# A change to a kernel

A Trainium2 kernel in raw Bass. Each change is traced through the code before it is run; then its result is given, and at the end why.

## The inputs

From the reference program:

~~~python
kernel_name = 'mk_seq_postln_d1_jaxref_r4_d1c03f'
~~~

The reference program's inputs, by name, type and shape:

~~~text
L0_attn_hidden_state: float32 [2, 1024, 512]
L0_attn_Wq: float32 [512, 512]
L0_attn_bq: float32 [512]
L0_attn_Wk: float32 [512, 128]
L0_attn_bk: float32 [128]
L0_attn_Wv: float32 [512, 128]
L0_attn_bv: float32 [128]
L0_attn_Wo: float32 [512, 512]
L0_attn_bo: float32 [512]
L0_ffn_gate_w: float32 [32, 512]
L0_ffn_w_gate_up: float32 [32, 512, 704]
L0_ffn_w_down: float32 [32, 352, 512]
L0_ffn_ws_gate_up: float32 [512, 1408]
L0_ffn_ws_down: float32 [704, 512]
~~~

## The kernel

This version passes the check below. Parts that the changes do not touch are left out, as marked.

~~~python
from contextlib import ExitStack
import concourse.bass as bass
from concourse import mybir
F32 = mybir.dt.float32
BF16 = mybir.dt.bfloat16
I32 = mybir.dt.int32
U32 = mybir.dt.uint32
ALU = mybir.AluOpType
ACT = mybir.ActivationFunctionType
AX = mybir.AxisListType
P = 128
NB, SEQ, H = 2, 1024, 512
T = NB * SEQ
HC = H // P
NH, NG, HD = 32, 8, 16
REP = NH // NG
KV = NG * HD
UNITS = NB * NG
QT = SEQ // P
BLK = 512
NBLK = T // BLK
BT = BLK // P
TT = T // P
TERMS = [(0, 0), (0, 1), (1, 0), (1, 1), (0, 2), (2, 0)]
KR = HD * len(TERMS)
KM = KR + 3
STEPS = 2 * QT
S_PER_STEP = 2
NS = REP * QT // 2
LEAD = 12
E, K, G, TG = 32, 6, 8, 3
C = 96
SCALE = 16.0
I = 352
FT = [(0, 128), (128, 128), (256, 96)]
SI = 704
SFT = [(n * P, min(P, SI - n * P)) for n in range((SI + P - 1) // P)]
NSF = len(SFT)
SLOT_EXPERTS = 2
FIRST_TABLE_STEP = 4
FP, FR = 2, 4
EPS = 1e-5
ROOM1, ROOM3 = 2048, 256
GR = 4
def build(nc, x, Wq, bq, Wk, bk, Wv, bv, Wo, bo, gate_w, w_gate_up, w_down, ws_gate_up, ws_down, out):
    xf = x.rearrange("b s h -> (b s) h")
    of = out.rearrange("b s h -> (b s) h")
    q_parts = nc.dram_tensor("q_parts", (3, H, T), BF16).ap()
    k_parts = nc.dram_tensor("k_parts", (3, KV, T), BF16).ap()
    o_raw = nc.dram_tensor("o_raw", (UNITS, P, SEQ), F32).ap()
    inv_den = nc.dram_tensor("inv_den", (NB * NH, SEQ), F32).ap()
    x1_rows = nc.dram_tensor("x1_rows", (T, H), F32).ap()
    x1T_blocks = nc.dram_tensor("x1T_blocks", (NBLK, P, HC * BLK), F32).ap()
    total = nc.dram_tensor("total", (T + C, H), F32).ap()
    with ExitStack() as ctx:
        def sb(name, shape, dt, where=ctx):
            return where.enter_context(nc.sbuf_tensor(name, shape, dt))
        def sem(name):
            return ctx.enter_context(nc.semaphore(name))
        pair = [ctx.enter_context(nc.psum_tensor(f"pair{n}", [P, 1024], F32)) for n in range(4)]
        def bank(n):
            return pair[n // 2][:, (n % 2) * 512:(n % 2) * 512 + 512]
        ident = sb("ident", [P, P], F32)
        Wo_sb = sb("Wo_sb", [P, HC, H], F32)
        bo_bc = sb("bo_bc", [P, H], F32)
        gw_rows = sb("gw_rows", [E, H], F32)
        gwT = sb("gwT", [P, HC, E], F32)
        wsgu = sb("wsgu", [P, HC, 2 * SI], F32)
        wsd = sb("wsd", [P, NSF, H], F32)
        eps_col = sb("eps_col", [P, 1], F32)
        den_c = [sb(f"den_c{b}", [P, NH * SEQ // P], F32) for b in range(NB)]
        st1 = ExitStack()
        V_all = sb("V_all", [P, UNITS, QT, 32], F32, st1)
        V_unit = [sb(f"V_unit{k}", [P, QT, 32], F32, st1) for k in range(3)]
        Qa = [sb(f"Qa{k}", [KM, 2, REP, BLK], BF16, st1) for k in range(3)]
        Ka = [sb(f"Ka{k}", [KM, SEQ], BF16, st1) for k in range(3)]
        probs = [sb(f"probs{k}", [P, REP, BLK], F32, st1) for k in range(2)]
        rowmax = [sb(f"rowmax{k}", [P, NS], F32, st1) for k in range(2)]
        max_full = [sb(f"max_full{k}", [NS, P], F32, st1) for k in range(2)]
        max_rest = sb("max_rest", [NS, P], F32, st1)
        max_split = [sb(f"max_split{k}", [NS, 3, P], BF16, st1) for k in range(2)]
        o_sb = [sb(f"o_sb{k}", [P, BLK], F32, st1) for k in range(2)]
        sb("room1", [P, ROOM1], F32, st1)
        Wq_sb = sb("Wq_sb", [P, HC, H], F32, st1)
        Wk_sb = sb("Wk_sb", [P, HC, KV], F32, st1)
        Wv_sb = sb("Wv_sb", [P, HC, KV], F32, st1)
        bias_in = sb("bias_in", [P, HC + 1], F32, st1)
        bias_qk = sb("bias_qk", [P, HC + 1], F32, st1)
        bv_bc = sb("bv_bc", [P, KV], F32, st1)
        x_in = [sb(f"x_in{k}", [P, BT, H], F32, st1) for k in range(2)]
        xT = [sb(f"xT{k}", [P, HC, BLK], F32, st1) for k in range(2)]
        qk_full = [sb(f"qk_full{k}", [P, BLK], F32, st1) for k in range(2)]
        qk_rest = [sb(f"qk_rest{k}", [P, BLK], F32, st1) for k in range(2)]
        qk_split = [sb(f"qk_split{k}", [P, 3, BLK], BF16, st1) for k in range(2)]
        st1.close()
        st2 = ExitStack()
        logits = sb("logits", [P, TT, E], F32, st2)
        masked = sb("masked", [P, TT, E], F32, st2)
        gmax = sb("gmax", [P, TT, G], F32, st2)
        top8 = sb("top8", [P, TT, 8], F32, st2)
        r_gt = sb("r_gt", [P, TT, E], F32, st2)
        r_eq = sb("r_eq", [P, TT, E], F32, st2)
        r_cum = sb("r_cum", [P, TT, E], F32, st2)
        n_gt = sb("n_gt", [P, TT], F32, st2)
        keep_g = sb("keep_g", [P, TT, G], F32, st2)
        sel = sb("sel", [P, TT, E], F32, st2)
        sel_bf = sb("sel_bf", [P, TT, E], BF16, st2)
        seg8 = sb("seg8", [P, TT, G], F32, st2)
        seg16 = sb("seg16", [P, E, TT], F32, st2)
        seg32 = sb("seg32", [P, TT, E], F32, st2)
        zsum = sb("zsum", [P, TT], F32, st2)
        weight = sb("weight", [P, TT, E], F32, st2)
        tile_count = sb("tile_count", [P, E, TT], F32, st2)
        tile_cum = sb("tile_cum", [P, E, TT], F32, st2)
        slot_of = sb("slot_of", [P, E, TT], BF16, st2)
        before = sb("before", [P, P], BF16, st2)
        all_ones = sb("all_ones", [P, P], BF16, st2)
        iota_c = sb("iota_c", [P, TT, C], BF16, st2)
        facts = sb("facts", [P, E, TT, 6], BF16, st2)
        onehot = [sb(f"onehot{k}", [P, TT, C], BF16, st2) for k in range(2)]
        spare_row = sb("spare_row", [C, 1], F32, st2)
        table = sb("table", [C, E, 6], F32, st2)
        slot_w = sb("slot_w", [C, E], F32, st2)
        slot_src = sb("slot_src", [C, E], F32, st2)
        slot_src_i = sb("slot_src_i", [C, E], I32, st2)
        slot_dst_i = sb("slot_dst_i", [C, E], I32, st2)
        src_i = [sb(f"src_i{k}", [C, 1], I32, st2) for k in range(GR)]
        dst_i = [sb(f"dst_i{k}", [C, 1], I32, st2) for k in range(GR)]
        w_col = [sb(f"w_col{k}", [C, 1], F32, st2) for k in range(GR)]
        zero_rows = sb("zero_rows", [C, H], F32, st2)
        st3 = ExitStack()
        pre1 = [sb(f"pre1_{k}", [P, H], F32, st3) for k in range(2)]
        stats1 = [sb(f"stats1_{k}", [P, 6], F32, st3) for k in range(2)]
        mv1 = [sb(f"mv1_{k}", [P, 2], F32, st3) for k in range(2)]
# ... lines 135 to 140 stand in the diff
        x_res = [sb(f"x_res{k}", [P, BT, H], F32, st3) for k in range(2)]
        st3.close()
        st6 = ExitStack()
        wgu = [sb(f"wgu{k}", [P, HC, 2 * I], F32, st6) for k in range(2)]
        wd = [sb(f"wd{k}", [P, len(FT), H], F32, st6) for k in range(2)]
        xg = [sb(f"xg{k}", [C, H], F32, st6) for k in range(GR)]
        xgT = [sb(f"xgT{k}", [P, HC, C], F32, st6) for k in range(2)]
        e_sig = [sb(f"e_sig{k}", [P, len(FT), C], F32, st6) for k in range(2)]
        e_hid = [sb(f"e_hid{k}", [P, len(FT), C], F32, st6) for k in range(2)]
        e_out = [sb(f"e_out{k}", [C, H], F32, st6) for k in range(2)]
        st4 = ExitStack()
        sx = [sb(f"sx{k}", [P, HC, BLK], F32, st4) for k in range(2)]
        sx_rows = sb("sx_rows", [P, BT, H], F32, st4)
        s_sig = [sb(f"s_sig{k}", [P, BLK], F32, st4) for k in range(2)]
        s_hid = sb("s_hid", [P, NSF, BLK], F32, st4)
        s_sum = [sb(f"s_sum{k}", [P, BT, H], F32, st4) for k in range(2)]
        st4.close()
        st7 = ExitStack()
        wgu += [sb(f"wgu{k}", [P, HC, 2 * I], F32, st7) for k in range(2, GR)]
        wd += [sb(f"wd{k}", [P, len(FT), H], F32, st7) for k in range(2, GR)]
        st7.close()
        st5 = ExitStack()
        f_in = [sb(f"f_in{k}", [P, FP, H], F32, st5) for k in range(FR)]
        f_out = [sb(f"f_out{k}", [P, FP, H], F32, st5) for k in range(FR)]
        stats2 = [sb(f"stats2_{k}", [P, FP, 6], F32, st5) for k in range(2)]
        mv2 = [sb(f"mv2_{k}", [P, FP, 2], F32, st5) for k in range(2)]
        std2 = [sb(f"std2_{k}", [P, FP, 1], F32, st5) for k in range(2)]
        inv2 = [sb(f"inv2_{k}", [P, FP, 1], F32, st5) for k in range(2)]
        shift2 = [sb(f"shift2_{k}", [P, FP, 1], F32, st5) for k in range(2)]
        st5.close()
# ... lines 171 to 178 left out
        x_loaded = [sem(f"x_loaded{k}") for k in range(2)]
        x_turned = sem("x_turned")
# ... lines 181 to 194 left out
        gw_ready = sem("gw_ready")
        qk_loaded = [sem(f"qk_loaded{k}") for k in range(3)]
        v_unit_ready = sem("v_unit_ready")
        s_ready = sem("s_ready")
        s_reduced = sem("s_reduced")
        max_turned = sem("max_turned")
        max_kept = sem("max_kept")
        max_step = sem("max_step")
        max_ready = sem("max_ready")
        max_rows = [sem(f"max_rows{k}") for k in range(2)]
        st_ready = sem("st_ready")
        exp_done = sem("exp_done")
        pv_done = sem("pv_done")
        o_copied = sem("o_copied")
        o_stored = [sem(f"o_stored{k}") for k in range(2)]
        den_loaded = sem("den_loaded")
        inv_stored = sem("inv_stored")
        nd_loaded = [sem(f"nd_loaded{k}") for k in range(2)]
        res_loaded = [sem(f"res_loaded{k}") for k in range(2)]
        res_ready = sem("res_ready")
        den_inv = sem("den_inv")
        mix_in = sem("mix_in")
        y_done = sem("y_done")
        pre_done = sem("pre_done")
        stats_done = sem("stats_done")
        mv_done = sem("mv_done")
        std_done = sem("std_done")
        inv_done = sem("inv_done")
# ... lines 223 to 228 stand in the diff
        x1T_stored = [sem(f"x1T_stored{k}") for k in range(2)]
        r_step = sem("r_step")
        r_consts = sem("r_consts")
        rp_step = sem("rp_step")
        r_diff = sem("r_diff")
        r_exp = sem("r_exp")
        sel_ready = sem("sel_ready")
        counts_done = sem("counts_done")
        pos_done = sem("pos_done")
        facts_ready = sem("facts_ready")
        hot_ready = sem("hot_ready")
        table_done = sem("table_done")
        table_kept = sem("table_kept")
        slots_ready = sem("slots_ready")
        sx_loaded = [sem(f"sx_loaded{k}") for k in range(2)]
        sx1_loaded = sem("sx1_loaded")
        s_gate = sem("s_gate")
        s_up = sem("s_up")
        s_silu = sem("s_silu")
        s_hidden = sem("s_hidden")
        s_down = sem("s_down")
        s_added = sem("s_added")
        s_stored = [sem(f"s_stored{k}") for k in range(2)]
        spare_zero = sem("spare_zero")
        spare_stored = sem("spare_stored")
        wgu_loaded = [sem(f"wgu_loaded{k}") for k in range(GR)]
        wd_loaded = [sem(f"wd_loaded{k}") for k in range(GR)]
        src_ready = sem("src_ready")
# ... lines 257 to 266 left out
        f_loaded = [sem(f"f_loaded{k}") for k in range(FR)]
        f_stats = sem("f_stats")
        f_mv = sem("f_mv")
        f_std = sem("f_std")
        f_inv = sem("f_inv")
        f_shift = sem("f_shift")
        f_even = sem("f_even")
        f_odd = sem("f_odd")
        f_stored = [sem(f"f_stored{k}") for k in range(FR)]
        waited = {e.engine: sem(f"waited_{n}") for n, e in (("pool", nc.gpsimd), ("dve", nc.vector), ("sp", nc.sync))}
        def settle(eng):
            eng.sem_inc(waited[eng.engine], 1)
        JOBS = HC + 1
        EARLY = NBLK // NB
        EARLY_TILES = S_PER_STEP * LEAD
        SKIPPED = (NBLK - EARLY) * (2 * JOBS + BT) - EARLY_TILES
        def early_tile(blk, j, a):
            i = (blk - EARLY) * (2 * JOBS + BT) + 2 * j + a - SKIPPED
            return i if i >= 0 else None
        def job_bank(blk, j):
            return bank(2 + j) if blk < EARLY else bank(4 + (JOBS * (blk - EARLY) + j) % 3)
        def project_sync(sp):
            sp.dma_start(x_in[0][:], xf[0:BLK, :].rearrange("(t p) h -> p t h", p=P)).then_inc(x_loaded[0], 16)
            for dst, src in ((Wq_sb, Wq), (Wk_sb, Wk), (Wv_sb, Wv)):
                sp.dma_start(dst[:], src.rearrange("(c p) n -> p c n", p=P)).then_inc(w_loaded, 16)
            with nc.allow_non_contiguous_dma(reason="biases as columns"):
                sp.dma_start(bias_in[:, 0:HC], bq.rearrange("(c p) -> p c", p=P)).then_inc(w_loaded, 16)
                sp.dma_start(bias_in[:, HC:HC + 1], bk.rearrange("(c p) -> p c", p=P)).then_inc(w_loaded, 16)
            sp.dma_start(bv_bc[:], bv.rearrange("(a n) -> a n", a=1).broadcast_to([P, KV])).then_inc(w_loaded, 16)
# ... lines 296 to 306 stand in the diff
                    load_unit(sp, 0, 0)
                for j in range(JOBS):
                    m = JOBS * blk + j
                    sp.wait_ge(part3, m + 1)
                    tok = slice(blk * BLK, (blk + 1) * BLK)
                    dst = q_parts[:, j * P:(j + 1) * P, tok] if j < HC else k_parts[:, :, tok]
                    sp.dma_start(dst.rearrange("s p n -> p s n"), qk_split[m % 2][:]).then_inc(parts_stored[m % 2], 16)
                if blk == EARLY:
                    load_unit(sp, 1, 1)
        def project_pool(pool):
            pool.sem_inc(max_ready, 2)
            nc.gpsimd.memset(ident[:], 0.0).then_inc(pool_step, 1)
            pool.wait_ge(pool_step, 1)
            nc.gpsimd.affine_select(out=ident[:], in_=ident[:], compare_op=ALU.not_equal, fill=1.0, base=0,
                                    pattern=[[-1, P]], channel_multiplier=1).then_inc(consts_made, 1)
            pool.wait_ge(consts_made, 1)
            nc.gpsimd.memset(eps_col[:], EPS).then_inc(consts_made, 1)
            pool.wait_ge(consts_made, 2)
            for k in range(3):
                nc.gpsimd.memset(Ka[k][KR:KM, :], -1.0).then_inc(consts_made, 1)
                pool.wait_ge(consts_made, 3 + k)
            with pool.Fori(0, NB) as i:
                for m in range(2 * JOBS):
                    pool.wait_ge(rest_ready, 2 * JOBS * i + m + 3)
                    settle(pool)
                    nc.gpsimd.tensor_copy(qk_split[m % 2][:, 1, :], qk_rest[m % 2][:]).then_inc(part2, 1)
        def project_tensor(pe):
            pe.wait_ge(consts_made, 5)
            def turn(blk, c):
                k = blk % 2
                if c == 0:
                    pe.wait_ge(x_loaded[k], 16 * (blk // 2) + 16)
                pe.wait_ge(xT_act if c % 2 == 0 else xT_dve, 2 * blk + c // 2 + 1)
                for t in range(BT):
                    last = nc.tensor.transpose(bank(c % 2)[:, t * P:(t + 1) * P], x_in[k][:, t, c * P:(c + 1) * P], ident[:])
                last.then_inc(x_turned, 1)
            def early(blk, j, a):
# ... lines 344 to 350 left out
                if i == NS + 1:
                    nc.tensor.transpose(pair[1][0:NS, 0:P], rowmax[0][:], ident[:]).then_inc(max_turned, 1)
                    pe.wait_ge(max_kept, 1)
                h, qt = n // (QT // 2), n % (QT // 2)
                for half in range(2):
                    last = nc.tensor.matmul(pair[1][:, half * 512:(half + 1) * 512], Qa[0][0:KR, g, h, qt * P:(qt + 1) * P],
                                            Ka[0][0:KR, half * 512:(half + 1) * 512], start=True, stop=True)
                last.then_inc(s_ready, 1)
# ... lines 359 to 361 left out
            for blk in range(NBLK):
# ... lines 363 to 365 left out
                for j in range(JOBS):
                    pe.wait_ge(full_ready, JOBS * blk + j + (1 if blk < EARLY else JOBS - 2))
                    w = Wq_sb[:, :, j * P:(j + 1) * P] if j < HC else Wk_sb[:]
                    for c in range(HC):
                        last = nc.tensor.matmul(job_bank(blk, j), w[:, c, :], xT[k][:, c, :], start=(c == 0), stop=(c == HC - 1))
                        if c == HC // 2 - 1:
                            early(blk, j, 0)
                    last.then_inc(job_done, 1)
                    early(blk, j, 1)
                    if j < HC and blk + 1 < NBLK:
                        turn(blk + 1, j)
                pe.wait_ge(v_kept, blk + 1)
                for t in range(BT):
                    for c in range(HC):
                        last = nc.tensor.matmul(bank(7)[:, t * P:(t + 1) * P], xT[k][:, c, t * P:(t + 1) * P],
                                                Wv_sb[:, c, :], start=(c == 0), stop=(c == HC - 1))
                    if t == BT - 1:
                        last.then_inc(v_done, 1)
                    early(blk, JOBS, t)
        def project_scalar(act):
            act.sem_inc(xT_act, 1)
            act.sem_inc(full_ready, JOBS)
            act.wait_ge(bias_ready, 2)
            def keep(blk, c):
                act.wait_ge(x_turned, HC * blk + c + 1)
                act.wait_ge(v_done, blk + 1)
                nc.scalar.activation(xT[blk % 2][:, c, :], bank(0), ACT.Copy).then_inc(xT_act, 1)
            for c in (0, 2):
                keep(0, c)
            for blk in range(NBLK):
                for j in range(JOBS):
# ... lines 397 to 402 left out
                    if j in (0, 2) and blk + 1 < NBLK:
# ... lines 404 to 406 left out
                    nc.scalar.activation(qk_split[m][:, 0, :], qk_full[m][:], ACT.Copy).then_inc(part1, 1)
        def project_vector(dve):
            dve.sem_inc(xT_dve, 1)
            dve.sem_inc(s_reduced, 2)
            dve.sem_inc(rest_ready, 2)
# ... lines 412 to 415 left out
            dve.sem_inc(v_kept, 1)
            dve.wait_ge(ones_made, 1)
            def keep(blk, c):
                dve.wait_ge(x_turned, HC * blk + c + 1)
                dve.wait_ge(v_done, blk + 1)
                nc.vector.tensor_copy(xT[blk % 2][:, c, :], bank(1)).then_inc(xT_dve, 1)
# ... lines 422 to 429 left out
            for blk in range(NBLK):
                for a in range(2):
                    early(blk, 0, a)
                for j in range(JOBS):
# ... lines 434 to 439 left out
                    if j in (1, 3) and blk + 1 < NBLK:
# ... lines 441 to 452 left out
                nc.vector.tensor_tensor(dst, bank(7).rearrange("p (t g d) -> p t g d", t=BT, g=NG),
# ... lines 454 to 456 left out
            nc.vector.tensor_copy(gwT[:], bank(7)[:, 0:HC * E].rearrange("p (c e) -> p c e", c=HC)).then_inc(gw_ready, 1)
        def known(e, *which):
            return isinstance(e, int) and e in which
        def load_unit(sp, u, buf):
            b, g = u // NG, u % NG
            for s, (kp, qp) in enumerate(TERMS):
                rows = slice(s * HD, (s + 1) * HD)
                for qb in range(2):
                    sp.dma_start(Qa[buf][rows, qb, :, :],
                                 q_parts[qp, bass.ds(g * REP * HD, REP * HD), bass.ds(b * SEQ + qb * BLK, BLK)]
                                 .rearrange("(h d) n -> d h n", h=REP)).then_inc(qk_loaded[buf], 16)
                sp.dma_start(Ka[buf][rows, :], k_parts[kp, bass.ds(g * HD, HD), bass.ds(b * SEQ, SEQ)])\
# ... lines 469 to 477 left out
        def attend_sync(sp):
            for k in range(2):
                sp.wait_ge(parts_stored[k], 16 * (JOBS * NB + 1))
# ... lines 481 to 485 left out
            def store_o(u, qb):
                sp.wait_ge(o_copied, 2 * u + qb + 1)
                sp.dma_start(o_raw[u, :, qb * BLK:(qb + 1) * BLK] if isinstance(u, int) else
                             o_raw[bass.ds(u, 1), :, qb * BLK:(qb + 1) * BLK].rearrange("a p n -> (a p) n"),
# ... lines 490 to 518 left out
        def attend_pool(pool):
# ... lines 520 to 538 left out
            for k in range(2):
                pool.sem_inc(max_rows[k], 48)
            split_max(0, 0)
            pool.wait_ge(v_kept, NBLK + 1)
# ... lines 543 to 577 left out
        def turn_max(pe, g, qb, last=False):
            pe.wait_ge(s_reduced, NS * (g + 1) + (2 if last else 3))
            nc.tensor.transpose(pair[0][0:NS, 0:P], rowmax[qb][:], ident[:]).then_inc(max_turned, 1)
# ... lines 581 to 592 left out
        def attend_tensor(pe):
            pe.wait_ge(v_kept, NBLK + 1)
            pe.wait_ge(gw_loaded, 16)
            for c in range(HC):
                last = nc.tensor.transpose(bank(7)[:, c * E:(c + 1) * E], gw_rows[:, c * P:(c + 1) * P], ident[0:E, 0:E])
            last.then_inc(gw_turned, 1)
            pe.wait_ge(full_ready, JOBS * (NBLK + 1))
            pe.wait_ge(xT_act, 2 * NBLK + 1)
            pe.wait_ge(xT_dve, 2 * NBLK + 1)
            pe.wait_ge(gw_ready, 1)
            def pv(u, s, buf):
# ... lines 604 to 609 left out
                for h in range(REP):
                    last = nc.tensor.matmul(bank(7)[32 * h:32 * h + 32, :], V_unit[buf][:, kt, :],
                                            probs[s % 2][:, h, :], start=(kt == 0), stop=(kt == QT - 1),
                                            tile_position=(0, 32 * h))
                last.then_inc(pv_done, 1)
            def emit(u, buf, round_):
                first = known(u, 0)
                final = known(u, UNITS - 1)
                def st(s, h):
# ... lines 619 to 624 left out
                    mm = nc.tensor.matmul(bank(4 + (buf + n) % 3), Ka[buf][0:KM, kt * P:(kt + 1) * P],
# ... lines 626 to 630 left out
                for s in range(STEPS):
# ... lines 632 to 643 left out
                    if final and s == STEPS // 2 + LEAD - STEPS:
                        turn_max(pe, 2 * u + 1, 1, last=True)
# ... lines 646 to 671 left out
        def attend_scalar(act):
            for qb in range(2):
                act.sem_inc(o_stored[qb], 16)
            def copy_o(u, qb):
                act.wait_ge(pv_done, STEPS * u + QT * (qb + 1))
                act.wait_ge(o_stored[qb], 16 * u + 16)
                nc.scalar.activation(o_sb[qb][:], bank(7), ACT.Copy).then_inc(o_copied, 1)
            def emit(u, buf, _):
                first = known(u, 0)
                for s in range(STEPS):
                    if not (first and s < 2):
                        act.wait_ge(pv_done, STEPS * u + s - 1)
                    for h in range(REP):
                        n = REP * s + h
                        act.wait_ge(st_ready, REP * STEPS * u + n + 1)
                        nc.scalar.activation(probs[s % 2][:, h, :], bank(4 + (buf + n) % 3), ACT.Exp).then_inc(exp_done, 1)
# ... lines 688 to 706 left out
        def load_mix(sp, b, k):
            if b > 0:
                sp.wait_ge(y_done, BT * (NB * (b - 1) + k) + 3 * BT)
            sp.wait_ge(inv_stored, 16 * b + 16)
            for c in range(HC):
                rows = slice(b * NH + 8 * c, b * NH + 8 * c + 8)
                tok = slice(k * BLK, (k + 1) * BLK)
                sp.dma_start(num[k][:, c, :], heads[rows, 0:HD, tok]).then_inc(nd_loaded[k], 16)
                sp.dma_start(inv[k][:, c, :], inv_den[rows, tok].rearrange("h (a n) -> h a n", a=1).broadcast_to([8, HD, BLK]))\
                  .then_inc(nd_loaded[k], 16)
            blk = NB * b + k
            if b > 0:
                sp.wait_ge(pre_done, BT * (NB * (b - 1) + k) + 3 * BT)
            sp.dma_start(x_res[k][:], xf[blk * BLK:(blk + 1) * BLK, :].rearrange("(t p) h -> p t h", p=P))\
              .then_inc(res_loaded[k], 16)
        def mix_sync(sp):
            load_den(sp, 1)
            store_inv(sp, 1)
            for k in range(2):
                load_mix(sp, 1, k)
        ND = 16 * HC * 2
        def mix_piece(pool, b, i):
            k, i = i // (HC + BT), i % (HC + BT)
            if i < HC:
                pool.wait_ge(nd_loaded[k], ND * b + ND)
                nc.gpsimd.tensor_tensor(num[k][:, i, :], num[k][:, i, :], inv[k][:, i, :], ALU.mult).then_inc(mix_in, 1)
            else:
                pool.wait_ge(res_loaded[k], 16 * b + 16)
                pool.wait_ge(w2_loaded, 80)
                nc.gpsimd.tensor_tensor(x_res[k][:, i - HC, :], x_res[k][:, i - HC, :], bo_bc[:], ALU.add).then_inc(res_ready, 1)
        def mix_pool(pool):
            for i in range(2 * (HC + BT)):
# ... lines 739 to 744 stand in the diff
                pe.wait_ge(pre_done, BT * blk + t + 2 * BT - 1)
                for c in range(HC):
                    last = nc.tensor.matmul(bank(t % 2), num[k][:, c, t * P:(t + 1) * P], Wo_sb[:, c, :],
                                            start=(c == 0), stop=(c == HC - 1))
                last.then_inc(y_done, 1)
            def turn_tile(blk, k, t):
                pe.wait_ge(x1_done, BT * blk + t + 1)
                pe.wait_ge(x1T_kept, BT * blk + t + 1)
# ... lines 753 to 766 stand in the diff
                    blk = 2 * b + t // BT
                    if t % BT == 0:
                        pe.wait_ge(mix_in, HC * blk + HC)
                    project_tile(blk, t // BT, t % BT)
                project_next(0)
                project_next(1)
                for t in range(2 * BT):
# ... lines 774 to 782 stand in the diff
            invert_den(dve, 1)
            with dve.Fori(0, NB) as b:
                for k in range(2):
                    blk = 2 * b + k
                    dve.wait_ge(res_ready, BT * blk + BT)
                    dve.wait_ge(x1_stored[k], 16 * b + 16)
                    for t in range(BT):
                        n = BT * blk + t
                        dve.wait_ge(y_done, n + 2 * BT + 1)
                        nc.vector.tensor_tensor(pre1[t % 2][:], bank(t % 2), x_res[k][:, t, :], ALU.add).then_inc(pre_done, 1)
                        dve.wait_ge(pre_done, n + 2 * BT + 1)
                        nc.vector.bn_stats(stats1[t % 2][:], pre1[t % 2][:]).then_inc(stats_done, 1)
                        dve.wait_ge(stats_done, n + 1)
                        settle(dve)
                        nc.vector.bn_aggr(mv1[t % 2][:], stats1[t % 2][:]).then_inc(mv_done, 1)
                        dve.wait_ge(std_done, n + 1)
                        nc.vector.reciprocal(std1[t % 2][:, 1:2], std1[t % 2][:, 0:1]).then_inc(inv_done, 1)
# ... lines 800 to 810 stand in the diff
            act.wait_ge(consts_made, 5)
            with act.Fori(0, NB) as b:
                for k in range(2):
                    blk = 2 * b + k
                    def std(t):
                        n = BT * blk + t
                        act.wait_ge(mv_done, n + 1)
                        nc.scalar.activation(std1[t % 2][:, 0:1], mv1[t % 2][:, 1:2], ACT.Sqrt, bias=eps_col[:],
                                             scale=1.0).then_inc(std_done, 1)
                    def keep(t):
                        n = BT * blk + t
                        act.wait_ge(x1_turned, n + 1)
                        if t == 0:
# ... lines 824 to 834 stand in the diff
                    act.wait_ge(x1T_kept, BT * blk + BT + 2)
                    act.dma_start(x1T_blocks[bass.ds(blk, 1), :, :].rearrange("a p n -> (a p) n"),
                                  x1T[k][:].rearrange("p c n -> p (c n)")).then_inc(x1T_stored[k], 16)
        def route_pool(pool):
            pool.wait_ge(pv_done, STEPS * UNITS)
            pool.wait_ge(mix_in, HC * NBLK)
            nc.gpsimd.memset(seg8[:], 1.0).then_inc(rp_step, 1)
            nc.gpsimd.memset(seg32[:], 1.0).then_inc(rp_step, 1)
            nc.gpsimd.memset(seg16[:], 1.0).then_inc(rp_step, 1)
            nc.gpsimd.memset(all_ones[:], 1.0).then_inc(rp_step, 1)
            pool.wait_ge(rp_step, 4)
            nc.gpsimd.memset(seg8[:, :, 0:1], 0.0).then_inc(r_consts, 1)
            nc.gpsimd.memset(seg32[:, :, 0:1], 0.0).then_inc(r_consts, 1)
            nc.gpsimd.memset(seg16[:, :, 0:1], 0.0).then_inc(r_consts, 1)
            nc.gpsimd.affine_select(out=before[:], in_=all_ones[:], compare_op=ALU.is_gt, fill=0.0, base=0,
                                    pattern=[[1, P]], channel_multiplier=-1).then_inc(r_consts, 1)
            nc.gpsimd.iota(iota_c[:], pattern=[[0, TT], [1, C]], base=0, channel_multiplier=0,
                           allow_small_or_imprecise_dtypes=True).then_inc(r_consts, 1)
            nc.gpsimd.iota(facts[:, :, :, 0:1], pattern=[[0, E], [0, TT], [0, 1]], base=0, channel_multiplier=1,
                           allow_small_or_imprecise_dtypes=True).then_inc(r_consts, 1)
            nc.gpsimd.iota(facts[:, :, :, 1:2], pattern=[[0, E], [1, TT], [0, 1]], base=0, channel_multiplier=0,
                           allow_small_or_imprecise_dtypes=True).then_inc(r_consts, 1)
            nc.gpsimd.memset(facts[:, :, :, 5:6], 1.0).then_inc(r_consts, 1)
            nc.gpsimd.iota(spare_row[:], pattern=[[0, 1]], base=T, channel_multiplier=1,
                           allow_small_or_imprecise_dtypes=True).then_inc(r_consts, 1)
            nc.gpsimd.memset(zero_rows[:], 0.0).then_inc(spare_zero, 1)
            pool.wait_ge(spare_zero, 1)
            pool.dma_start(total[T:T + C, :], zero_rows[:]).then_inc(spare_stored, 16)
        def route_vector(dve):
# ... lines 864 to 870 left out
            def choose(dst, values, width, nth, seg):
                for t in range(TT):
                    last = nc.vector.max(out=top8[:, t, :], in_=values[:, t, :])
                link(last)
# ... lines 875 to 888 left out
            dve.wait_ge(logit_kept, NB + 1)
# ... lines 890 to 915 left out
            cnt = bank(7).rearrange("p (t e) -> p e t", t=TT)
            link(nc.vector.tensor_copy(tile_count[:], cnt))
            link(nc.vector.tensor_tensor_scan(tile_cum[:].rearrange("p e t -> p (e t)"), seg16[:].rearrange("p e t -> p (e t)"),
                                              tile_count[:].rearrange("p e t -> p (e t)"), 0.0, ALU.mult, ALU.add))
            link(nc.vector.tensor_tensor(tile_cum[:], tile_cum[:], tile_count[:], ALU.subtract))
            dve.wait_ge(pos_done, 1)
            link(nc.vector.tensor_tensor(tile_cum[:], bank(6).rearrange("p (t e) -> p e t", t=TT), tile_cum[:], ALU.add))
            link(nc.vector.scalar_tensor_tensor(out=tile_cum[:], in0=tile_cum[:], scalar=1.0,
                                                in1=sel[:].rearrange("p t e -> p e t"), op0=ALU.add, op1=ALU.mult))
            nc.vector.tensor_scalar(slot_of[:], tile_cum[:], -1.0, None, ALU.add).then_inc(facts_ready, 1)
            dve.wait_ge(facts_ready, 1)
        def route_scalar(act):
            shared_silu(act, 0, 0)
            act.wait_ge(r_diff, 1)
            act.wait_ge(r_step, 20)
            nc.scalar.activation(weight[:], masked[:], ACT.Exp).then_inc(r_exp, 1)
        def route_tensor(pe):
            pe.wait_ge(sel_ready, 1)
            chosen = sel_bf[:].rearrange("p t e -> p (t e)")
            nc.tensor.matmul(bank(7), all_ones[:], chosen, start=True, stop=True).then_inc(counts_done, 1)
            nc.tensor.matmul(bank(6), before[:], chosen, start=True, stop=True).then_inc(pos_done, 1)
        def shared_sync(sp):
            def load_T(blk):
                sp.wait_ge(s_up, NSF * blk + 1)
                sp.wait_ge(x1T_stored[blk % 2], 16 * (blk // 2) + 32)
                sp.dma_start(sx[blk % 2][:].rearrange("p c n -> p (c n)"), x1T_blocks[blk]).then_inc(sx_loaded[blk % 2], 16)
            def load_rows(blk):
                sp.wait_ge(s_added, BT * blk + BT)
                sp.dma_start(sx_rows[:], x1_rows[blk * BLK:(blk + 1) * BLK, :].rearrange("(t p) h -> p t h", p=P))\
                  .then_inc(sx1_loaded, 16)
            sp.wait_ge(mix_in, HC * NBLK)
# ... lines 947 to 953 stand in the diff
                sp.wait_ge(x1T_stored[k], 16 * (NB + 1))
            load_rows(0)
            for e in range(2):
                load_wgu(sp, e, e)
                load_wd(sp, e, e)
            for blk in range(1, NBLK):
                if blk > 1:
                    load_T(blk)
                load_rows(blk)
        def shared_tensor(pe):
            pe.wait_ge(x1T_kept, TT + 2)
            pe.wait_ge(pre_done, TT + 2 * BT)
            def gate_up(blk, f):
                k = blk % 2
                f0, fn = SFT[f]
                if f == 0:
                    pe.wait_ge(sx_loaded[k], 16 * (blk // 2) + 16)
                pe.wait_ge(s_hidden, NSF * blk + f + 1)
                for dst, off, done in ((bank(f % 2), 0, s_gate), (bank(2 + f % 2), SI, s_up)):
                    for c in range(HC):
                        last = nc.tensor.matmul(dst[0:fn, :], wsgu[:, c, off + f0:off + f0 + fn], sx[k][:, c, :],
                                                start=(c == 0), stop=(c == HC - 1))
                    last.then_inc(done, 1)
                if blk == 0 and f == 1:
                    route_tensor(pe)
                for e in table_experts(NSF * blk + f):
                    slot_table(pe, e)
            for blk in range(NBLK):
                for f in range(0 if blk == 0 else 1, NSF):
                    gate_up(blk, f)
                if blk + 1 < NBLK:
                    gate_up(blk + 1, 0)
                pe.wait_ge(s_hidden, NSF * blk + NSF + 2)
                for t in range(BT):
                    pe.wait_ge(s_added, BT * blk + t + BT - 1)
                    for f, (f0, fn) in enumerate(SFT):
                        last = nc.tensor.matmul(bank(4 + t % 2), s_hid[0:fn, f, t * P:(t + 1) * P], wsd[0:fn, f, :],
                                                start=(f == 0), stop=(f == NSF - 1))
                    last.then_inc(s_down, 1)
# ... lines 993 to 996 left out
        def slot_table(pe, e):
            pe.wait_ge(hot_ready, e + 1)
            for t in range(TT):
                last = nc.tensor.matmul(bank(6)[0:C, 6 * e:6 * e + 6], onehot[e % 2][:, t, :], facts[:, e, t, :],
                                        start=(t == 0), stop=(t == TT - 1))
            last.then_inc(table_done, 1)
# ... lines 1003 to 1007 left out
        def shared_silu(act, blk, f):
# ... lines 1009 to 1011 left out
            nc.scalar.activation(s_sig[f % 2][0:fn, :], bank(f % 2)[0:fn, :], ACT.Silu).then_inc(s_silu, 1)
        def shared_scalar(act):
            for blk in range(NBLK):
# ... lines 1015 to 1018 left out
                act.dma_start(total[blk * BLK:(blk + 1) * BLK, :].rearrange("(t p) h -> p t h", p=P),
                              s_sum[blk % 2][:]).then_inc(s_stored[blk % 2], 16)
        def shared_hidden(dve, blk, f):
# ... lines 1022 to 1026 left out
            nc.vector.tensor_tensor(s_hid[0:fn, f, :], s_sig[f % 2][0:fn, :], bank(2 + f % 2)[0:fn, :],
                                    ALU.mult).then_inc(s_hidden, 1)
        def shared_vector(dve):
            for blk in range(NBLK):
# ... lines 1031 to 1044 left out
                for t in range(BT):
                    dve.wait_ge(s_down, BT * blk + t + BT + 1)
                    nc.vector.tensor_tensor(s_sum[k][:, t, :], bank(4 + t % 2), sx_rows[:, t, :], ALU.add).then_inc(s_added, 1)
        def slot_rows(dve):
            dve.wait_ge(table_done, E + 2)
            nc.vector.tensor_copy(table[:], bank(6)[0:C, 0:6 * E].rearrange("p (e s) -> p e s", s=6)).then_inc(table_kept, 1)
# ... lines 1051 to 1082 left out
        def experts_sync(sp):
# ... lines 1084 to 1092 left out
            sp.wait_ge(s_up, NSF * (NBLK + 2))
            sp.wait_ge(s_hidden, NSF * NBLK + 2)
            sp.wait_ge(s_down, TT + BT)
            sp.wait_ge(s_added, TT + BT)
            for k in range(2):
                sp.wait_ge(s_stored[k], 16 * (NB + 1))
            by_rounds(sp, emit)
        def experts_pool(pool):
            pool.wait_ge(slots_ready, SLOT_STEPS)
            for k in range(2):
                pool.wait_ge(x1_stored[k], 16 * (NB + 1))
# ... lines 1104 to 1138 left out
            for k in range(2):
                pool.wait_ge(s_stored[k], 16 * (NB + 1))
            pool.wait_ge(spare_stored, 16)
            by_rounds(pool, emit)
        def experts_tensor(pe):
            pe.wait_ge(s_added, TT + BT)
            pe.wait_ge(s_hidden, NSF * NBLK + 2)
            pe.wait_ge(table_kept, 1)
            def turn(e, k, r):
# ... lines 1148 to 1150 left out
                for c in range(HC):
                    last = nc.tensor.transpose(bank(0)[:, c * C:(c + 1) * C], xg[k][:, c * P:(c + 1) * P], ident[0:C, 0:C])
                last.then_inc(xg_turned, 1)
            def up(e, k, r):
# ... lines 1155 to 1158 left out
                for b0, off in ((1 + k % 2, 0), (3 + k % 2, I)):
                    for f, (f0, fn) in enumerate(FT):
                        for c in range(HC):
                            last = nc.tensor.matmul(bank(b0)[0:fn, f * C:(f + 1) * C], wgu[k][:, c, off + f0:off + f0 + fn],
                                                    xgT[k % 2][:, c, :], start=(c == 0), stop=(c == HC - 1))
                last.then_inc(e_up, 1)
            def down(e, k, r):
# ... lines 1166 to 1169 left out
                for f, (f0, fn) in enumerate(FT):
                    last = nc.tensor.matmul(bank(5 + k % 2)[0:C, :], e_hid[k % 2][0:fn, f, :], wd[k][0:fn, f, :],
                                            start=(f == 0), stop=(f == len(FT) - 1))
                last.then_inc(e_down, 1)
# ... lines 1174 to 1185 left out
        def experts_scalar(act):
            def copy_T(e, k, r):
# ... lines 1188 to 1190 left out
                nc.scalar.activation(xgT[k % 2][:], bank(0)[:, 0:HC * C].rearrange("p (c n) -> p c n", c=HC), ACT.Copy)\
                  .then_inc(xgT_ready, 1)
            def silu(e, k, r):
# ... lines 1194 to 1196 left out
                nc.scalar.activation(e_sig[k % 2][:, 0:2, :], bank(1 + k % 2)[:, 0:2 * C].rearrange("p (f n) -> p f n", f=2),
                                     ACT.Silu).then_inc(e_silu, 1)
                nc.scalar.activation(e_sig[k % 2][0:FT[2][1], 2, :], bank(1 + k % 2)[0:FT[2][1], 2 * C:3 * C],
# ... lines 1200 to 1206 left out
        def experts_vector(dve):
            def hidden(e, k, r):
# ... lines 1209 to 1211 left out
                nc.vector.tensor_tensor(e_hid[k % 2][:, 0:2, :], e_sig[k % 2][:, 0:2, :],
                                        bank(3 + k % 2)[:, 0:2 * C].rearrange("p (f n) -> p f n", f=2),
                                        ALU.mult).then_inc(e_hidden, 1)
                nc.vector.tensor_tensor(e_hid[k % 2][0:FT[2][1], 2, :], e_sig[k % 2][0:FT[2][1], 2, :],
                                        bank(3 + k % 2)[0:FT[2][1], 2 * C:3 * C], ALU.mult).then_inc(e_hidden, 1)
            def scale(e, k, r):
# ... lines 1218 to 1221 left out
                nc.vector.tensor_scalar(e_out[k % 2][:], bank(5 + k % 2)[0:C, :], w_col[k][:, 0:1], None,
# ... lines 1223 to 1231 left out
        def finish_sync(sp):
            sp.wait_ge(scattered, 16 * E)
            sp.wait_ge(s_added, TT + BT)
            with sp.Fori(0, NB) as b:
# ... lines 1236 to 1240 left out
            for k in range(FR):
                sp.wait_ge(f_stored[k], 16 * (NB + 1))
        def finish_vector(dve):
            with dve.Fori(0, NB) as b:
# ... lines 1245 to 1267 left out
        def finish_scalar(act):
            act.sem_inc(f_odd, FR)
            for k in range(FR):
                act.sem_inc(f_stored[k], 16)
            with act.Fori(0, NB) as b:
# ... lines 1273 to 1306 left out
        def _(pe):
            pe.sem_inc(v_done, 2)
            pe.sem_inc(max_turned, 2)
            project_tensor(pe)
            attend_tensor(pe)
            pe.sem_inc(s_up, 2 * NSF)
            pe.sem_inc(s_down, BT)
            pe.sem_inc(table_done, 2)
# ... lines 1315 to 1318 left out
        def _(act):
            for k in range(2):
                act.sem_inc(parts_stored[k], 16)
# ... lines 1322 to 1329 left out
        def _(dve):
# ... lines 1331 to 1333 left out
            dve.sem_inc(s_hidden, 2)
            dve.sem_inc(s_added, BT)
            for k in range(2):
                dve.sem_inc(s_stored[k], 16)
# ... lines 1338 to 1340 left out
            dve.sem_inc(f_even, FR)
# ... lines 1342 to 1345 left out
def kernel(**inputs):
# ... lines 1347 to 1355 left out
    args.append(nc.dram_tensor("out_0", (NB, SEQ, H), F32, kind="ExternalOutput").ap())
    build(nc, *args)
    return run(nc, [arrays], core_ids=[0]).results[0]["out_0"]
~~~

## The check

Each version is built for the chip and then run in the instruction-level simulator with its race detector on. The run must end, and the outputs must be finite and agree with the reference within bounds. A version can fail by a data race, a semaphore race, a deadlock, NaN or inf, wrong values, a read of memory that it has not written, or a refusal by the build. The simulator fills memory that was never written with NaN and refuses most reads of bytes that still belong to an earlier tile.

## Change 1, to the kernel above

~~~diff
--- before.py
+++ after.py
@@ -135,6 +135,7 @@
         std1 = [sb(f"std1_{k}", [P, 2], F32, st3) for k in range(2)]
         x1_out = [sb(f"x1_out{k}", [P, BT, H], F32, st3) for k in range(2)]
         x1T = [sb(f"x1T{k}", [P, HC, BLK], F32, st3) for k in range(2)]
+        logitT = [sb(f"logitT{k}", [P, P], F32, st3) for k in range(2)]
         sb("room3", [P, ROOM3], F32, st3)
         num = [sb(f"num{k}", [P, HC, BLK], F32, st3) for k in range(2)]
         inv = [sb(f"inv{k}", [P, HC, BLK], F32, st3) for k in range(2)]
@@ -223,6 +224,8 @@
         x1_done = sem("x1_done")
         x1_turned = sem("x1_turned")
         x1T_kept = sem("x1T_kept")
+        logitT_done = sem("logitT_done")
+        logitT_kept = sem("logitT_kept")
         logit_done = sem("logit_done")
         logit_kept = sem("logit_kept")
         x1_stored = [sem(f"x1_stored{k}") for k in range(2)]
@@ -296,11 +299,10 @@
             sp.dma_start(x_in[1][:], xf[BLK:2 * BLK, :].rearrange("(t p) h -> p t h", p=P)).then_inc(x_loaded[1], 16)
             sp.dma_start(gw_rows[:], gate_w).then_inc(gw_loaded, 16)
             for blk in range(NBLK):
-                if 1 <= blk < NBLK - 1:
-                    sp.wait_ge(x_turned, HC * blk)
-                    rows = xf[(blk + 1) * BLK:(blk + 2) * BLK, :]
-                    sp.dma_start(x_in[(blk + 1) % 2][:], rows.rearrange("(t p) h -> p t h", p=P))\
-                      .then_inc(x_loaded[(blk + 1) % 2], 16)
+                if blk + 2 < NBLK:
+                    sp.wait_ge(x_turned, HC * (blk + 1))
+                    rows = xf[(blk + 2) * BLK:(blk + 3) * BLK, :]
+                    sp.dma_start(x_in[blk % 2][:], rows.rearrange("(t p) h -> p t h", p=P)).then_inc(x_loaded[blk % 2], 16)
                 if blk == EARLY:
                     for k in range(2):
                         sp.wait_ge(parts_stored[k], 16 * (JOBS + 1))
@@ -739,6 +741,7 @@
                 mix_piece(pool, 1, i)
         def mix_tensor(pe):
             pe.sem_inc(y_done, 2 * BT)
+            pe.sem_inc(logit_done, 1)
             pe.wait_ge(o_copied, 2 * UNITS)
             pe.wait_ge(gw_ready, 1)
             def project_tile(blk, k, t):
@@ -753,14 +756,22 @@
                 for c in range(HC):
                     last = nc.tensor.transpose(bank(2 + t % 2)[:, c * P:(c + 1) * P], x1_out[k][:, t, c * P:(c + 1) * P], ident[:])
                 last.then_inc(x1_turned, 1)
-            def logit_tile(b, t):
-                pe.wait_ge(x1T_kept, 2 * BT * b + t + 3)
-                if t == 0:
+            def block_logits(b, k):
+                blk = 2 * b + k
+                pe.wait_ge(x1T_kept, BT * blk + BT + 2)
+                pe.wait_ge(logitT_kept, blk + 1)
+                for c in range(HC):
+                    for t in range(BT):
+                        last = nc.tensor.matmul(bank(4)[E * t:E * t + E, k * P:(k + 1) * P], gwT[:, c, :],
+                                                x1T[k][:, c, t * P:(t + 1) * P], start=(c == 0), stop=(c == HC - 1),
+                                                tile_position=(0, E * t))
+                last.then_inc(logitT_done, 1)
+            def turn_logits(b, k):
+                pe.wait_ge(logitT_kept, 2 * b + k + 3)
+                if k == 0:
                     pe.wait_ge(logit_kept, b + 1)
-                for c in range(HC):
-                    last = nc.tensor.matmul(bank(4)[:, t * E:(t + 1) * E], x1T[t // BT][:, c, t % BT * P:(t % BT + 1) * P],
-                                            gwT[:, c, :], start=(c == 0), stop=(c == HC - 1))
-                if t == 2 * BT - 1:
+                last = nc.tensor.transpose(bank(5)[:, k * P:(k + 1) * P], logitT[k][:], ident[:])
+                if k == 1:
                     last.then_inc(logit_done, 1)
             with pe.Fori(0, NB) as b:
                 def project_next(t):
@@ -774,9 +785,12 @@
                     if t + 2 < 2 * BT:
                         project_next(t + 2)
                     turn_tile(2 * b + t // BT, t // BT, t % BT)
-                    if t > 0:
-                        logit_tile(b, t - 1)
-                logit_tile(b, 2 * BT - 1)
+                    if t == BT:
+                        block_logits(b, 0)
+                    if t == BT + 1:
+                        turn_logits(b, 0)
+                block_logits(b, 1)
+                turn_logits(b, 1)
         def mix_vector(dve):
             dve.sem_inc(pre_done, 2 * BT)
             dve.sem_inc(logit_kept, 1)
@@ -800,11 +814,12 @@
                         dve.wait_ge(inv_done, n + 1)
                         nc.vector.tensor_scalar(x1_out[k][:, t, :], pre1[t % 2][:], mv1[t % 2][:, 0:1], std1[t % 2][:, 1:2],
                                                 ALU.subtract, ALU.mult).then_inc(x1_done, 1)
-                dve.wait_ge(logit_done, b + 1)
+                dve.wait_ge(logit_done, b + 2)
                 nc.vector.tensor_copy(logits[:, bass.ds(2 * BT * b, 2 * BT), :],
-                                      bank(4)[:, 0:2 * BT * E].rearrange("p (t e) -> p t e", t=2 * BT)).then_inc(logit_kept, 1)
+                                      bank(5)[:, 0:2 * BT * E].rearrange("p (t e) -> p t e", t=2 * BT)).then_inc(logit_kept, 1)
         def mix_scalar(act):
             act.sem_inc(x1T_kept, 2)
+            act.sem_inc(logitT_kept, 2)
             for k in range(2):
                 act.sem_inc(x1_stored[k], 16)
                 act.sem_inc(x1T_stored[k], 16)
@@ -824,11 +839,19 @@
                             act.wait_ge(x1T_stored[k], 16 * b + 16)
                         nc.scalar.activation(x1T[k][:, :, t * P:(t + 1) * P],
                                              bank(2 + t % 2).rearrange("p (c n) -> p c n", c=HC), ACT.Copy).then_inc(x1T_kept, 1)
+                    def keep_logits(k):
+                        act.wait_ge(logitT_done, 2 * b + k + 1)
+                        act.wait_ge(logit_done, b + 1)
+                        nc.scalar.activation(logitT[k][:], bank(4)[:, k * P:(k + 1) * P], ACT.Copy).then_inc(logitT_kept, 1)
                     std(0)
                     for t in range(BT):
                         if t + 1 < BT:
                             std(t + 1)
                         keep(t)
+                        if k == 1 and t == 0:
+                            keep_logits(0)
+                    if k == 1:
+                        keep_logits(1)
                     act.wait_ge(x1_done, BT * blk + BT)
                     act.dma_start(x1_rows[bass.ds(blk * BLK, BLK), :].rearrange("(t p) h -> p t h", p=P),
                                   x1_out[k][:]).then_inc(x1_stored[k], 16)
@@ -947,7 +970,7 @@
             sp.wait_ge(pre_done, BT * (NBLK + 1))
             load_T(0)
             load_T(1)
-            sp.wait_ge(logit_done, NB)
+            sp.wait_ge(logit_done, NB + 1)
             sp.wait_ge(x1_done, TT)
             for k in range(2):
                 sp.wait_ge(x1_stored[k], 16 * (NB + 1))
~~~

### Trace

1. The hunks, in order.
- Allocation: `logitT`, two [P, P] F32 buffers, is inserted in `st3` before `room3`, so `num`, `inv` and `x_res` move up.
- Semaphores `logitT_done` and `logitT_kept` are added.
- `project_sync`: the x loads are re-indexed (`x_in`, `x_turned`, `x_loaded`).
- `mix_tensor`: `logit_done` starts at 1; `logit_tile` is replaced by `block_logits` (bank 4) and `turn_logits` (bank 5), and the call sites move.
- `mix_vector`: waits for `logit_done` b+2 and reads bank 5.
- `mix_scalar`: `logitT_kept` starts at 2; `keep_logits` is added.
- `shared_sync`: waits for `logit_done` NB+1.

2. The x loads. The new code at blk 0 waits for `x_turned` 4 and loads block 2 into `x_in[0]`. At blk 1 it waits for 8 and loads block 3 into `x_in[1]`. Could SP stall before its stores? Of the x loads, `turn(0, c)` needs only block 0's. `turn(1, j)` runs inside PE's block 0 jobs, whose stores SP has already issued before it waits for 8. Block 1 was loaded before the loop. `x_loaded[0]` reaches 32 only after block 0's turns, so its two loads never overlap in flight. This closes.

3. `block_logits` operands. gwT[:, c, :] is [128, 32] and x1T is [128, 128], giving [32, 128] at partitions 32t with `tile_position=(0, E * t)`. The four groups are open together in one bank, but each lies in its own quadrant. The Trainium skill's PSUM page says `first_mm` clears the bank only on the quadrants written, so they stay independent. k=1's start clears bits, not data.

4. Layout. `logitT[k]` holds row 32t+e and column token; the transpose into bank 5 columns k*128 gives token rows and column (4k+t)*32+e. The DVE view `(t e)` with t=8 matches. The first writer of all 128 partitions of `logitT` is `keep_logits`. No mistake here.

5. Bank 4 reuse. Could block 1's matmuls overwrite bank 4 while ACT reads block 0's part? For b=0, k=1 the wait is `logitT_kept` >= 2, already met by the initial 2. However, `turn_logits(0, 0)` at t=5 comes first on PE and waits for 3, which means `keep_logits(0)` has finished. For b=1, k=0 the earlier `turn_logits(0, 1)` waited for 4. Ordered.

6. Bank 5 and `logitT` reuse. `turn_logits(1, 0)` waits for `logit_kept` >= 2, after DVE's first copy. DVE waits for `logit_done` 2, then 3, with initial 1. `keep_logits` in b=1 waits for `logit_done` 2, after both b=0 transposes, since the tensor page states that matmuls complete in program order. SP's final wait for 3 matches 1+2.

7. Deadlock. ACT at k=1, t=0 issues std(0), std(1), keep(0), then `keep_logits(0)`, which needs PE's `block_logits(b, 0)` at t=4. Before it PE needs `project_next(6)` (`pre_done` 13, tiles 0..4) and `turn_tile` 4 (x1 of tile 4, whose std is issued). At t=5 `project_next(7)` needs pre of tile 5, and `turn_tile` 5 needs std(1), issued before keep(0). No cycle. `keep_logits(1)` follows keep(3), which `block_logits(b, 1)` needs (`x1T_kept` 10 for b=0).

8. x1T overwrite by the next b: keep(0) waits for an `x1_turned` that PE issues after both `block_logits`. Ordered. The shared down projection's writes to banks 4 and 5 come after `route_tensor` waits for `sel_ready`, which follows the logits copies on DVE.

9. The moved buffers. `st3` and `st6` start at the same address, right after `st2`, because `st3` closes first. Offsets from that base, in bytes per partition:
- Up to `std1`: pre1 4096, stats1 48, mv1 16, std1 16 = 4176.
- x1_out 16384 gives 20560; x1T 16384 gives 36944.
- Before the change: room3 1024 gives 37968; num[0] ends at 46160, num[1] at 54352.
- After the change: logitT 1024 first, then room3, giving 38992; num[0] ends at 47184, num[1] covers 47184 to 55376.

10. `st6` from the same base: wgu 22528, wd 12288 (34816), xg 8192 (43008), xgT 3072 (46080), e_sig 2304 (48384), e_hid 2304 (50688), e_out 4096 (54784). `st4` follows, so `sx[0]` covers 54784 to 62976. Before the change num[1] ended 432 bytes below `sx[0]`; now its last 592 bytes are the first 592 bytes of `sx[0]`. Rounding the small stats buffers to 32 bytes adds 112 to `st3` and makes it no better. `ROOM3` is unchanged.

11. Is `load_T(0)` ordered after the last read of num[1]? SP waits for `mix_in` HC*NBLK, which covers Pool's products; then `pre_done` >= BT*(NBLK+1) = 20. `pre_done` starts at 2*BT = 8, so 20 means 12 tiles, that is blocks 0 to 2. `load_T(0)` adds `s_up` >= 1 (the printed initial increment is 2*NSF) and `x1T_stored[0]` >= 32, which is block 0's store. The wait for `logit_done` NB+1 comes after `load_T`.

12. Who still reads those bytes? The tail 592 bytes of num[1] are c=3, columns 364 to 511. In block 3, `project_tile` reads `num[k][:, c, t * P:(t + 1) * P]` for t=2 and t=3, which are tiles 14 and 15. Nothing in SP's waits covers those matmuls: at `pre_done` 20 they need not have run. The DMA into `sx[0]` and PE's reads of num[1] touch the same SBUF bytes unordered. The old waits sufficed because `sx` then lay over `inv` and the finished `x_res[0]` only.

13. Other overlaps. `logitT` itself lies over `xg`, written only after `slots_ready`. Against `st1`, `num` moves further beyond `o_sb` and over projection buffers that are finished. `sx[1]` lies over `inv`, finished by `mix_in`.

14. Weighing. The logits handshake holds. The insertion without any reduction of `room3` pushes `num[1]` under `sx[0]`, whose load is released while block 3's projections still read `num[1]`. Wrong values could follow, but the unordered pair itself should be reported first: a data race is the forecast.

Verdict before the run: it fails with a data race (chance of passing: 6 in 100).

### Result

The version failed with a data race.

~~~text
RaceCondition: Single-core race (core 0)
READ(num1) without proper synchronization with prior op WRITE(sx0) that updates sx_loaded0 to 16, but this READ only waited on sx_loaded0 >= 0. The prior op is SDMA packets on HWDGE queue of SP (qSPDynamicHW) engines 0,1,2,3,4,5,6,7,8,9,10,11,12,13,14,15 (#492 on engine 0).
Prior Instruction I-633 :  SP DMACopy wait:S[x1T_stored0]>=32 out=[dt.float32@sx0_set:[[2048, 128], [1, 2048]]] in=[dt.float32@x1T_blocks_set:[[2048, 128], [1, 2048]]] queue=qSPDynamicHW mode=Copy oob_is_err=True cce_op=AluOpType.bypass single_packet=False ant_dge_precooked=True  update:S[sx_loaded0]+=16
Current Instruction I-5104 :  PE Matmult out=[dt.float32@pair0_set:[[1024, 128], [1, 512]]] in=[dt.float32@Wo_sb_set+1536:[[2048, 128], [1, 512]], dt.float32@num1_set+1792:[[2048, 128], [1, 128]]] start_tensor_calc=False stop_tensor_calc=True tile_size=(128, 128) tile_position=(0, 0)  update:S[y_done]++1
~~~

## Trying a fix

Steps 9 to 12 found it: I-633 writes `sx0`, while I-5104 reads `num1` from element 1792, the c=3, t=2 slice those steps name. A repair must return `num` to its old address; `logitT` needs 1024 bytes, exactly the size of the filler `room3`.

~~~diff
--- before.py
+++ after.py
@@ -137,5 +137,4 @@
         x1T = [sb(f"x1T{k}", [P, HC, BLK], F32, st3) for k in range(2)]
         logitT = [sb(f"logitT{k}", [P, P], F32, st3) for k in range(2)]
-        sb("room3", [P, ROOM3], F32, st3)
         num = [sb(f"num{k}", [P, HC, BLK], F32, st3) for k in range(2)]
         inv = [sb(f"inv{k}", [P, HC, BLK], F32, st3) for k in range(2)]
~~~

`logitT` now fills the 1024 bytes of `room3`, so `num`, `inv` and `x_res` return to the addresses of the passing version and `num[1]` ends below `sx[0]`. The new tenants of those bytes lie over finished projection weights and under `xg`, which is written only after `slots_ready`. The total space shrinks. What remains is a fault in the logits handshake or the x loads that this race hid; a recount finds none. Chance of passing: 92 in 100.

The patched version passed the check.

The run confirms the layout cure in the simulator; the patched version was not run on a chip. The overlap is gone without a new wait, and neither an overlap of work nor a part of the change is given up. The old address of `num` was not the only repair, as the word "must" above has it: a wait for `pre_done` 24 before `load_T(0)` would also order the write after the last reads of `num[1]` (not run). The space that shrinks is that of `st3` alone; by the printed sizes `st6` with `st4` reaches further, so the peak does not change. `ROOM3` has no use left in the printed lines. The logits handshake and the re-indexed x loads passed together with the patch; neither was tested alone, so neither is proven.

## Why change 1 failed

The deciding rule, that unordered accesses to shared bytes race, is the checker's, and the Trainium skill's architecture page calls unsynced concurrent access to the same memory a real hazard. Before the change no wait ordered these two accesses either; the gap between the two address ranges alone kept them apart. A chip could multiply x1 data in place of attention output (not run).

The trace in hindsight. The forecast of the trace was right. Steps 9 to 12 decided it: the layout sums, then waits that cover only 12 of 16 tiles. Step 8's "after `route_tensor` waits for `sel_ready`" leans on an increment in left-out lines. The patched version keeps the logits code and the x loads of the change, so its pass supports the closings of steps 2 to 8 in the simulator. By the sums of steps 9 and 10, before rounding, it also puts the last 432 bytes of `sx[1]` back over `x_res[0]`, whose last reads `pre_done` at 20 covers.

To carry over. When a buffer is inserted or enlarged in a region whose addresses a later phase reuses, add up both layouts in bytes and check, for every newly overlapping pair, that the later phase's first writes are ordered after the earlier phase's last accesses.
